# A change to a kernel

A Trainium2 kernel in Tile. Each change is traced through the code before it is run; then its result is given, and at the end why.

## The reference

~~~python
import numpy as np
import jax
import jax.numpy as jnp
def _softmax(x, axis=-1):
    return jax.nn.softmax(x, axis=axis)
def _gelu(x):
    return jax.nn.gelu(x, approximate=True)
def _silu(x):
    return jax.nn.silu(x)
def _sigmoid(x):
    return jax.nn.sigmoid(x)
def _layernorm(x, axis=-1, eps=1e-05):
    m = jnp.mean(x, axis=axis, keepdims=True)
    v = jnp.var(x, axis=axis, keepdims=True)
    return (x - m) / jnp.sqrt(v + eps)
def _scatter_add(tgt, idx, src, axis=0):
    return tgt.at[idx].add(src)
def _segment_sum(src, seg, n):
    return jax.ops.segment_sum(src, seg, n)
kernel_name = 'mk_flamingo_gated_d1_seqx_r4_717db2'
def setup_inputs(seed: int=0):
    np.random.seed(seed)
    _w = jnp.asarray
    def _rec_inputs():
        import jax
        import jax.numpy as jnp
        _rk = jax.random.key(seed)
        x = -0.0002928 + 1 * jax.random.normal(jax.random.fold_in(_rk, 1), (4, 1024, 256), jnp.float32)
        _lenS = 1024 - jax.random.randint(jax.random.fold_in(_rk, 7), (4,), 0, max(1, 1024 // 4) + 1, jnp.int32)
        _lenS2 = 64 - jax.random.randint(jax.random.fold_in(_rk, 8), (4,), 0, max(1, 64 // 4) + 1, jnp.int32)
        _ctx_1024P = jax.random.normal(jax.random.fold_in(_rk, 11), (4, 16, 256), jnp.float32)
        _ctx_1024c = jax.random.dirichlet(jax.random.fold_in(_rk, 511), 0.3 * jnp.ones((16,), jnp.float32), (4, 64))
        _ctx_1024t = jnp.einsum('bsk,bkd->bsd', _ctx_1024c, _ctx_1024P)
        _ctx_1024t = _ctx_1024t * jax.lax.rsqrt(jnp.mean(jnp.square(_ctx_1024t)) + 1e-12) * 0.953939
        ctx_1024 = -1.39393e-06 + 0.999914 * (_ctx_1024t + 0.3 * jax.random.normal(jax.random.fold_in(_rk, 611), (4, 64, 256), jnp.float32))
        _g = jax.random.normal(jax.random.fold_in(_rk, 9001), (2, 1), jnp.float32)
        _g = jnp.sign(_g) * jnp.maximum(jnp.abs(_g), 1.0) + (_g == 0) * 1.0
        g_xattn = _g[0]
        g_ffn = _g[1]
        return (x, ctx_1024, g_xattn, g_ffn)
    x, ctx_1024, g_xattn, g_ffn = _rec_inputs()
    def _L0_xattn_setup():
        import jax, jax.numpy as jnp
        import numpy as np
        B, L, D_MODEL = (2, 512, 256)
        N_HEADS, D_K = (16, 64)
        key = jax.random.key(seed)
        ks = jax.random.split(key, 8)
        std = float(np.sqrt(2.0 / (D_MODEL + D_K)))
        std_p = float(np.sqrt(1.0 / (N_HEADS * D_K)))
        return {'q': jax.random.normal(ks[0], (B, L, D_MODEL), jnp.float32), 'k': jax.random.normal(ks[1], (B, L, D_MODEL), jnp.float32), 'v': jax.random.normal(ks[2], (B, L, D_MODEL), jnp.float32), 'w_qs': jax.random.normal(ks[3], (N_HEADS, D_MODEL, D_K), jnp.float32) * std, 'w_ks': jax.random.normal(ks[4], (N_HEADS, D_MODEL, D_K), jnp.float32) * std, 'w_vs': jax.random.normal(ks[5], (N_HEADS, D_MODEL, D_K), jnp.float32) * std, 'w_proj': jax.random.normal(ks[6], (D_MODEL, N_HEADS * D_K), jnp.float32) * std_p, 'b_proj': jnp.zeros((D_MODEL,), jnp.float32)}
    _L0_xattn_all = _L0_xattn_setup()
    _L0_xattn_in = {k: v for k, v in _L0_xattn_all.items() if k in ('w_qs', 'w_ks', 'w_vs', 'w_proj', 'b_proj')}
    del _L0_xattn_all
    def _L0_ffn_setup():
        import jax, jax.numpy as jnp
        import numpy as np
        K = 2
        key = jax.random.key(seed)
        k1, k2, k3, k4 = jax.random.split(key, 4)
        B, S, D, E, F = (2, 256, 256, 8, 1024)
        x = jax.random.normal(k1, (B, S, D), dtype=jnp.float32)
        gate_w = jax.random.normal(k2, (E, D), dtype=jnp.float32) * (1.0 / np.sqrt(D))
        w1 = jax.random.normal(k3, (E, D, F), dtype=jnp.float32) * (1.0 / np.sqrt(D))
        w2 = jax.random.normal(k4, (E, F, D), dtype=jnp.float32) * (1.0 / np.sqrt(F))
        return {'x': x, 'gate_w': gate_w, 'w1': w1, 'w2': w2}
    _L0_ffn_all = _L0_ffn_setup()
    _L0_ffn_in = {k: v for k, v in _L0_ffn_all.items() if k in ('gate_w', 'w1', 'w2')}
    del _L0_ffn_all
    return {'x': x, 'ctx_1024': ctx_1024, 'g_xattn': g_xattn, 'g_ffn': g_ffn, 'L0_xattn_w_qs': _L0_xattn_in['w_qs'], 'L0_xattn_w_ks': _L0_xattn_in['w_ks'], 'L0_xattn_w_vs': _L0_xattn_in['w_vs'], 'L0_xattn_w_proj': _L0_xattn_in['w_proj'], 'L0_xattn_b_proj': _L0_xattn_in['b_proj'], 'L0_ffn_gate_w': _L0_ffn_in['gate_w'], 'L0_ffn_w1': _L0_ffn_in['w1'], 'L0_ffn_w2': _L0_ffn_in['w2']}
def reference(x, ctx_1024, g_xattn, g_ffn, L0_xattn_w_qs, L0_xattn_w_ks, L0_xattn_w_vs, L0_xattn_w_proj, L0_xattn_b_proj, L0_ffn_gate_w, L0_ffn_w1, L0_ffn_w2):
    import jax
    import jax.numpy as jnp
    def _L0_xattn_ref(q, k, v, w_qs, w_ks, w_vs, w_proj, b_proj):
        import jax, jax.numpy as jnp
        import numpy as np
        B, L, D_MODEL = (2, 512, 256)
        N_HEADS, D_K = (16, 64)
        qh = jnp.einsum('bld,hdk->hblk', q, w_qs)
        kh = jnp.einsum('bld,hdk->hblk', k, w_ks)
        vh = jnp.einsum('bld,hdk->hblk', v, w_vs)
        attn = jax.nn.softmax(jnp.einsum('hblk,hbmk->hblm', qh, kh), axis=-1)
        out = jnp.einsum('hblm,hbmk->hblk', attn, vh) * qh
        out = out.transpose(1, 2, 0, 3).reshape(q.shape[0], q.shape[1], -1)
        return out @ w_proj.T + b_proj
    def _L0_ffn_ref(x, gate_w, w1, w2):
        import jax, jax.numpy as jnp
        import numpy as np
        K = 2
        D = x.shape[-1]
        xt = x.reshape(-1, D)
        T = xt.shape[0]
        E = gate_w.shape[0]
        logits = jnp.einsum('td,ed->te', xt, gate_w)
        w_topk, sel = jax.lax.top_k(logits, K)
        w_topk = jax.nn.softmax(w_topk.astype(jnp.float32), axis=-1).astype(x.dtype)
        combine = jnp.zeros((T, E), dtype=x.dtype)
        combine = combine.at[jnp.arange(T)[:, None], sel].add(w_topk)
        h = jax.nn.silu(jnp.einsum('td,edf->tef', xt, w1))
        y = jnp.einsum('tef,efd->ted', h, w2)
        out = jnp.einsum('ted,te->td', y, combine)
        return out.reshape(x.shape)
    x = x + jnp.tanh(g_xattn[0]) * _L0_xattn_ref(_layernorm(x, axis=-1), ctx_1024, ctx_1024, L0_xattn_w_qs, L0_xattn_w_ks, L0_xattn_w_vs, L0_xattn_w_proj, L0_xattn_b_proj)
    x = x + jnp.tanh(g_ffn[0]) * _L0_ffn_ref(_layernorm(x, axis=-1), L0_ffn_gate_w, L0_ffn_w1, L0_ffn_w2)
    return x
_drawn_inputs = setup_inputs
def setup_inputs(seed=0):
    import zlib
    import numpy as np
    out = dict(_drawn_inputs(seed))
    spreads = {'L0_xattn_b_proj': (0.0, 0.1)}
    factors = {}
    for name, (base, spread) in spreads.items():
        noise = np.random.default_rng([zlib.crc32(name.encode()), seed]).standard_normal(out[name].shape)
        drawn = base * np.exp(spread * noise) if base else spread * noise
        out[name] = jnp.asarray(drawn.astype(out[name].dtype))
    for name, factor in factors.items():
        out[name] = (out[name] * factor).astype(out[name].dtype)
    return out
~~~

## The kernel

This version passes the check below. Parts that the changes do not touch are left out, as marked.

~~~python
from contextlib import ExitStack, nullcontext
import concourse.bass as bass
import concourse.tile as tile
from concourse import mybir
from concourse._compat import with_exitstack
from concourse.masks import make_identity
F32 = mybir.dt.float32
I32 = mybir.dt.int32
AF = mybir.ActivationFunctionType
ALU = mybir.AluOpType
AX = mybir.AxisListType
PSUM = bass.MemoryType.PSUM
P = 128
EPS = 1e-5
NOWHERE = 1 << 20
@with_exitstack
def kernel_body(
    ctx: ExitStack,
    tc: tile.TileContext,
    x: bass.AP,
    context: bass.AP,
    g_xattn: bass.AP,
# ... lines 23 to 32 left out
):
    nc = tc.nc
    B, L, D = x.shape
    M = context.shape[1]
    H, _, DK = w_qs.shape
    E, _, F = w1.shape
    assert (D, M, DK, H % 2, F % P) == (256, 64, 64, 0, 0)
    T = 4
    G = T * P
    NG = B * L // G
    GB = L // G
    NP = H // 2
    NC = D // P
    NF = F // P
    N = B * L
    S = 2 * P
    NS = (2 * N + E * (S - 1)) // S
    SPARE = NS - 2 * N // S
    HG = NG // 2
    NA = -(-(2 * HG * G - E * (S - 1)) // S)
    NB = NS - NA
    NW = 8
    OFTEN, RARELY = 21, 23
    BEHIND = 12 * S
    Q = 32
    RW = D + 8
    const = ctx.enter_context(tc.tile_pool(name="const", bufs=1))
    blocks = ctx.enter_context(tc.tile_pool(name="blocks", bufs=1))
    shares = {"group": 8, "weight": 7, "hidden": 2}
    soft = ctx.enter_context(tc.tile_pool(name="soft", bufs=2))
    npool = ctx.enter_context(tc.tile_pool(name="n", bufs=3))
    rows = ctx.enter_context(tc.tile_pool(name="rows", bufs=2))
    work = ctx.enter_context(tc.tile_pool(name="work", bufs=3))
    routed = ctx.enter_context(tc.tile_pool(name="routed", bufs=6))
    small = ctx.enter_context(tc.tile_pool(name="small", bufs=3))
    ps2 = ctx.enter_context(tc.tile_pool(name="ps2", bufs=2, space=PSUM))
    ps1 = ctx.enter_context(tc.tile_pool(name="ps1", bufs=4, space=PSUM))
    def block(shape, name, share):
        return blocks.tile(shape, F32, tag=share, bufs=shares[share], name=name)
    def bank(name, spare=False):
        if spare:
            return ps2.tile([P, 2, 512], F32, tag="ps2", name=name)[:, 0]
        return ps1.tile([P, 512], F32, tag="ps1", name=name)
    xf = x.rearrange("b l d -> (b l) d").rearrange("(g t p) d -> g p t d", p=P, t=T)
    of = out.rearrange("b l d -> (b l) d").rearrange("(g t p) d -> g p t d", p=P, t=T)
    ctx_sb = soft.tile([P, NC, D], F32, tag="pr", name="ctx_sb")
# ... lines 79 to 81 left out
    dram = ctx.enter_context(tc.tile_pool(name="dram", bufs=1, space=bass.MemoryType.DRAM))
    table_rows = E * N + BEHIND
    table = dram.tile([table_rows, RW], F32, tag="table", name="table")
    outf = out.rearrange("b l d -> (b l) d")
    kept = [const.tile([P, T * RW], F32, tag=f"x{g}", name=f"x{g}") for g in range(NG)]
# ... lines 87 to 90 left out
    def later(load):
        for first in first_loads:
            tc.add_manual_dep(
                load.ins,
                first.ins.name,
                mybir.DependencyInfo(mybir.DependencyClass.Sync, mybir.DependencyReason.DATA),
                reason="in turn",
            )
        return load
    def load_heads(w, name, queues, share, heads_of):
        t = block([P, NC, H, DK], name, share)
        def load(heads):
            return [
                later(
                    queue.dma_start(
                        t[:, c, heads], w[heads, c * P : (c + 1) * P, :].rearrange("h p k -> p h k")
                    )
                )
                for c, queue in enumerate(queues)
            ]
# ... lines 111 to 115 left out
    wk, _ = next(load_wk)
# ... lines 117 to 125 left out
    ((wv, _),) = load_heads(w_vs, "wv", (nc.sync, nc.sync), "hidden", [slice(0, H)])
    bias = const.tile([P, D], F32, tag="bias", name="bias")
    nc.sync.dma_start(bias, b_proj.partition_broadcast(P))
    tg = const.tile([P, 2], F32, tag="tg", name="tg")
    nc.sync.dma_start(tg[:, 0:1], g_xattn.partition_broadcast(P))
    nc.sync.dma_start(tg[:, 1:2], g_ffn.partition_broadcast(P))
    W = P // T
    gw = const.tile([P, NC, W], F32, tag="gw", name="gw")
# ... lines 134 to 142 left out
    ident = const.tile([P, P], F32, tag="ident", name="ident")
# ... lines 144 to 146 left out
    eps = const.tile([P, 1], F32, tag="eps", name="eps")
    nc.vector.memset(eps, EPS)
    before = const.tile([P, E, E], F32, tag="before", name="before")
# ... lines 150 to 152 left out
    earlier = const.tile([P, P], F32, tag="earlier", name="earlier")
# ... lines 154 to 157 left out
    ones = const.tile([P, P], F32, tag="ones", name="ones")
    nc.gpsimd.memset(ones, 1.0)
    start_row = const.tile([P, E], F32, tag="start_row", name="start_row")
    nc.gpsimd.iota(start_row, pattern=[[N, E]], base=0, channel_multiplier=0, allow_small_or_imprecise_dtypes=True)
    token = const.tile([P, N // P], I32, tag="token", name="token")
    nc.gpsimd.iota(token, pattern=[[P, N // P]], base=0, channel_multiplier=1)
    edge = const.tile([1, N // P], F32, tag="edge", name="edge")
    nc.gpsimd.iota(edge, pattern=[[P, N // P]], base=0, channel_multiplier=0, allow_small_or_imprecise_dtypes=True)
    slot_no = const.tile([1, NB], F32, tag="slot_no", name="slot_no")
    nc.gpsimd.iota(slot_no, pattern=[[1, NB]], base=0, channel_multiplier=0, allow_small_or_imprecise_dtypes=True)
    next_expert = const.tile([1, 2 * E], F32, tag="next_expert", name="next_expert")
    nc.vector.memset(next_expert, 1.0)
    nc.vector.memset(next_expert[:, E - 1 : E], 1.0 - E)
    taken = const.tile([P, E], F32, tag="taken", name="taken")
# ... lines 172 to 177 left out
    empty = const.tile([P, RW], F32, tag="empty", name="empty")
# ... lines 179 to 182 left out
    def apart(tensor, dma, part=None, behind=()):
        writers = [writer for name in behind for writer in written[name]]
        tc.declare_no_dep(dma.ins, group=tensor, keep=writers, reason="different rows")
        tc.add_to_no_dep_group(tensor, dma.ins)
        for writer in writers:
            tc.add_manual_dep(
                dma.ins,
                writer.name,
                mybir.DependencyInfo(mybir.DependencyClass.Sync, mybir.DependencyReason.DATA),
                reason="rows of the part",
            )
        if part:
            written.setdefault(part, []).append(dma.ins)
    def clear(i, n):
        r = table_rows // P // n
        apart(
            "table",
            nc.sync.dma_start(
                table.rearrange("(i p r) w -> i p r w", p=P, r=r)[i],
                empty.unsqueeze(1).to_broadcast([P, r, RW]),
            ),
            "cleared",
        )
    def ln_stats(groups, name):
        n = len(groups) * T
        mv = small.tile([P, n, 2], F32, tag="mv", name=f"mv_{name}")
        for i in range(n):
            st = small.tile([P, 6], F32, tag="st", name=f"st_{name}_{i}")
# ... lines 211 to 214 left out
        rstd = small.tile([P, n, 1], F32, tag="rstd", name=f"rstd_{name}")
# ... lines 216 to 218 left out
    def ln_norm(g, stats, name):
        mv, rstd = stats[g]
        nT[g] = npool.tile([P, NC, G], F32, tag="nT", name=f"nT_{name}_{g}")
        first = g == 0 and name == "a"
# ... lines 223 to 225 left out
        elif first:
            keep = npool.tile([P, T, D], F32, tag="nT", name=f"keep_{name}_{g}")
        pt = [bank(f"pt_{name}_{g}_{c}", first) for c in range(NC)]
        for t in range(T):
            xn = keep[:, t, :] if keep is not None else work.tile([P, D], F32, tag="xn", name=f"xn_{name}_{g}_{t}")
# ... lines 231 to 241 left out
    def add_bias(g):
        nc.gpsimd.tensor_tensor(
            xg[g], xg[g], bias.unsqueeze(1).to_broadcast([P, T, D]), ALU.add
        )
    def transposed_context():
# ... lines 247 to 254 left out
        ctxT = npool.tile([P, NC, B * M], F32, tag="nT", name="ctxT")
# ... lines 256 to 280 left out
    def values(ctxT):
        n = 512 // P
        for b0 in range(0, B, 2):
            for p0 in range(0, NP, n):
# ... lines 285 to 302 left out
                yield
    def halves(name, share="group"):
        return [block([P, NP // 2, G], f"{name}_{i}", share) for i in range(2)]
    def of_pair(t, p):
        return t[p // (NP // 2)][:, p % (NP // 2), :]
    def queries(g, qT, pairs):
        for p in pairs:
            pq = bank(f"pq_{g}_{p}")
            for c in range(NC):
                nc.tensor.matmul(
                    pq,
                    wq[:, c, p * P : (p + 1) * P],
                    nT[g][:, c, :],
                    start=(c == 0),
                    stop=(c == NC - 1),
                )
            nc.scalar.copy(of_pair(qT, p), pq)
    newest = []
    def probabilities(g, t, qT):
        sc = ps2.tile([P, NP // 2, 2, 2, M], F32, tag="ps2", name=f"sc_{g}_{t}")
# ... lines 323 to 331 left out
        mx = small.tile([P, H], F32, tag="mx", name=f"mx_{g}_{t}")
        nc.vector.tensor_reduce(mx, scv, AX.X, ALU.max)
        pr = soft.tile([P, H, M], F32, tag="pr", name=f"pr_{g}_{t}")
# ... lines 335 to 338 left out
        sm = small.tile([P, H], F32, tag="sm", name=f"sm_{g}_{t}")
# ... lines 340 to 344 left out
        return pr
    def transpose_probabilities(g, t, pr, aT):
        prv = pr.rearrange("p (i j) m -> p i (j m)", j=2)
        n = 512 // P
        for p0 in range(0, NP, n):
            pt = bank(f"pa_{g}_{t}_{p0}")
            for i in range(n):
                nc.tensor.transpose(pt[:, i * P : (i + 1) * P], prv[:, p0 + i, :], ident)
            nc.scalar.copy(
                aT[p0 // n][:, :, t * P : (t + 1) * P], pt.rearrange("p (i q) -> p i q", i=n)
            )
# ... lines 356 to 387 left out
    R = GB * T
    def scores_of(shape, name):
        return small.tile([P] + shape, F32, tag=name.split("_")[0], bufs=1, name=name)
    def logits(g, lg):
# ... lines 392 to 401 left out
        lT = work.tile([P, D], F32, tag="xn", name=f"lT_{g}")[:, :P]
# ... lines 403 to 405 left out
        first = g % GB * T
# ... lines 407 to 409 left out
    def route(lg, name):
        cmp = soft.tile([P, 2, R, E, E], F32, tag="pr", name=f"cmp_{name}")
        ahead, same = cmp[:, 0], cmp[:, 1]
        shape = [P, R, E, E]
        other = lg.unsqueeze(2).to_broadcast(shape)
# ... lines 415 to 436 left out
        weight = scores_of([R, E], f"weight_{name}")
# ... lines 438 to 441 left out
    def place(groups, routing, name):
        rank, weight, chosen, prior = routing
        pr = bank(f"prow_{name}")[:, : R * E]
# ... lines 445 to 453 left out
        of_choice = soft.tile([P, 2, 2, R, E], F32, tag="pr", name=f"of_choice_{name}")
# ... lines 455 to 457 left out
        found = small.tile([P, 2, 2, R], F32, tag="found", bufs=1, name=f"found_{name}")
        nc.vector.tensor_reduce(found, of_choice, AX.X, ALU.add)
        to_row = routed.tile([P, 2, R], I32, tag="to_row", bufs=B, name=f"to_row_{name}")
# ... lines 461 to 464 left out
        return to_row, found
    def weigh(groups, places):
        _, found = places
        for i, g in enumerate(groups):
            for k in range(2):
                w = (D + 3, 0)[k]
                nc.vector.tensor_copy(
                    wider_rows[g][:, :, w : w + 1], found[:, k, 1, i * T : (i + 1) * T].unsqueeze(2)
                )
    def enter(groups, places, k, tiles):
        to_row, _ = places
        part = (slice(2, D + 4), slice(0, D + 2))[k]
# ... lines 477 to 488 left out
    def counts(name):
        pn = bank(f"pn_{name}")[:, :E]
        nc.tensor.matmul(pn, ones, taken, start=True, stop=True)
        count = const.tile([1, E], F32, tag=f"count_{name}", name=f"count_{name}")
        nc.vector.tensor_copy(count, pn[0:1, :])
        return count
    def edges_past(count, step, n, op, name, lowest=0):
        e = count.shape[1]
        full = soft.tile([1, e, n], F32, tag="pr", name=f"full_{name}")
        nc.vector.tensor_tensor(
            full,
            count.unsqueeze(2).to_broadcast([1, e, n]),
            edge[:, lowest : lowest + (n - 1) * step + 1 : step].unsqueeze(1).to_broadcast([1, e, n]),
            op,
        )
        past = const.tile([1, e], F32, tag=f"past_{name}", name=f"past_{name}")
        nc.vector.tensor_reduce(past, full, AX.X, ALU.add)
        return past
    def sum_before(slots, name):
        terms = soft.tile([1, E, E], F32, tag="pr", name=f"terms_{name}")
        nc.vector.tensor_tensor(
            terms, before[0:1], slots.unsqueeze(1).to_broadcast([1, E, E]), ALU.mult
        )
        total = const.tile([1, E], F32, tag=f"total_{name}", name=f"total_{name}")
        nc.vector.tensor_reduce(total, terms, AX.X, ALU.add)
        return total
    def vector(shape, name):
        return const.tile([1] + shape, F32, tag=name, name=name)
    def units_past(n, end, name):
        e = end.shape[1]
        past = soft.tile([1, 2, n, e], F32, tag="pr", name=f"behind_{name}")
        nc.vector.tensor_tensor(
            past[:, 0],
            slot_no[:, :n].unsqueeze(2).to_broadcast([1, n, e]),
            end.unsqueeze(1).to_broadcast([1, n, e]),
            ALU.is_ge,
        )
        return past
    def sum_of_past(past, steps, out):
        n, e = past.shape[2:]
        nc.vector.tensor_tensor(
            past[:, 1], past[:, 0], steps.unsqueeze(1).to_broadcast([1, n, e]), ALU.mult
        )
        nc.vector.tensor_reduce(out, past[:, 1], AX.X, ALU.add)
    def early_table():
        count = counts("a")
        nc.vector.tensor_scalar(count, count, -float(S), None, ALU.add)
        slots = edges_past(count, 2, N // S, ALU.is_ge, "a")
        left = sum_before(slots, "a")
        nc.vector.tensor_scalar(left, left, -1.0, float(NA), ALU.mult, ALU.add)
        nc.vector.tensor_scalar(left, left, 0.0, None, ALU.max)
        nc.vector.tensor_tensor(slots, slots, left, ALU.min)
        end = sum_before(slots, "end_a")
        nc.vector.tensor_tensor(end, end, slots, ALU.add)
        skip = vector([E], "skip_a")
        nc.vector.tensor_scalar(skip, slots, -float(S), float(N), ALU.mult, ALU.add)
        past = units_past(NA, end, "a")
        where = vector([2, NA], "where_a")
        nc.vector.tensor_reduce(where[:, 0], past[:, 0], AX.X, ALU.add)
        nc.vector.tensor_scalar(where[:, 0], where[:, 0], float(E - 1), None, ALU.min)
        sum_of_past(past, skip, where[:, 1])
        nc.vector.scalar_tensor_tensor(
            where[:, 1], slot_no[:, :NA], float(S), where[:, 1], ALU.mult, ALU.add
        )
        table = const.tile([1, 2, NA], I32, tag="table_a", name="table_a")
        nc.vector.tensor_copy(table, where)
        return table, slots
    def late_table(done):
        count = counts("b")
        blocks = edges_past(count, 1, N // P, ALU.is_gt, "blocks")
        pairs = edges_past(count, 2, N // S, ALU.is_gt, "pairs")
        nc.vector.tensor_tensor(pairs, pairs, done, ALU.subtract)
        nc.vector.scalar_tensor_tensor(blocks, done, -2.0, blocks, ALU.mult, ALU.add)
        odd = vector([E], "odd")
        nc.vector.scalar_tensor_tensor(odd, pairs, 2.0, blocks, ALU.mult, ALU.subtract)
        whole = vector([E], "whole")
        nc.vector.tensor_tensor(whole, pairs, odd, ALU.subtract)
        units = vector([2, E], "units")
        wide, other = units[:, 0], units[:, 1]
        nc.vector.tensor_tensor(wide, odd, whole, ALU.min)
        nc.vector.tensor_tensor(whole, whole, wide, ALU.subtract)
        nc.vector.scalar_tensor_tensor(other, wide, -2.0, pairs, ALU.mult, ALU.add)
        left = vector([1], "left")
        nc.vector.tensor_reduce(left, wide, AX.X, ALU.add)
        nc.vector.tensor_scalar(left, left, -float(P), float(P * NW), ALU.mult, ALU.add)
        room = edges_past(left, 2, NW // 2, ALU.is_ge, "room", 2)
        nc.vector.tensor_scalar(whole, whole, float(P), None, ALU.mult)
        twos = edges_past(whole, 3, N // S // 3, ALU.is_ge, "twos", 3)
        fit = sum_before(twos, "twos")
        nc.vector.tensor_scalar(fit, fit, -1.0, room, ALU.mult, ALU.add)
        nc.vector.tensor_scalar(fit, fit, 0.0, None, ALU.max)
        nc.vector.tensor_tensor(twos, twos, fit, ALU.min)
        nc.vector.scalar_tensor_tensor(wide, twos, 2.0, wide, ALU.mult, ALU.add)
        nc.vector.scalar_tensor_tensor(other, twos, -3.0, other, ALU.mult, ALU.add)
        start = vector([2 * E + 1], "start")
        nc.vector.scalar_tensor_tensor(start[:, :E], done, float(S), start_row[0:1], ALU.mult, ALU.add)
# ... lines 585 to 588 left out
        skip = vector([2 * E], "skip")
        nc.vector.tensor_tensor(skip, start[:, 1:], start[:, : 2 * E], ALU.subtract)
        flat = units.rearrange("o k e -> o (k e)")
        nc.vector.scalar_tensor_tensor(skip, flat, -float(S), skip, ALU.mult, ALU.add)
        nc.vector.scalar_tensor_tensor(skip[:, :E], wide, -float(P), skip[:, :E], ALU.mult, ALU.add)
        end = vector([2, E], "end")
        nc.vector.tensor_tensor(end[:, 0], sum_before(wide, "wide"), wide, ALU.add)
        nc.vector.tensor_tensor(end[:, 1], sum_before(other, "other"), other, ALU.add)
        n_wide = end[:, 0, E - 1 :]
        nc.vector.tensor_scalar(end[:, 1], end[:, 1], n_wide, None, ALU.add)
        in_use = const.tile([1, 1], I32, tag="in_use", name="in_use")
        nc.vector.tensor_copy(in_use, end[:, 1, E - 1 :])
        past = units_past(NB, end.rearrange("o k e -> o (k e)"), "b")
        where = vector([3, NB], "where_b")
        sum_of_past(past, next_expert, where[:, 0])
        nc.vector.tensor_scalar(where[:, 0], where[:, 0], float(E - 1), None, ALU.min)
        sum_of_past(past, skip, where[:, 1])
        nc.vector.tensor_scalar(where[:, 1], where[:, 1], start[:, 0:1], None, ALU.add)
        nc.vector.scalar_tensor_tensor(where[:, 1], slot_no, float(S), where[:, 1], ALU.mult, ALU.add)
        nc.vector.tensor_scalar(where[:, 2], slot_no, n_wide, float(P), ALU.min, ALU.mult)
        nc.vector.tensor_tensor(where[:, 1], where[:, 1], where[:, 2], ALU.add)
        nc.vector.tensor_scalar(where[:, 2], where[:, 1], float(S - E * N), None, ALU.add)
        wider = vector([NB], "wider")
        nc.vector.tensor_scalar(wider, slot_no, n_wide, None, ALU.is_lt)
        nc.vector.tensor_tensor(where[:, 2], where[:, 2], wider, ALU.mult)
        nc.vector.tensor_scalar(where[:, 2], where[:, 2], float(E * N), None, ALU.add)
        table = const.tile([1, 3, NB], I32, tag="table_b", name="table_b")
        nc.vector.tensor_copy(table, where)
        return table, in_use
    flat = [t[:, : T * D].rearrange("p (t d) -> p t d", d=D) for t in kept]
    inputs = [flat[g][:, i : i + 2] for i in (0, 2) for g in range(HG - 1)], flat[HG:] + flat[2:HG]
    outputs = [
        [flat[HG - 1][:, t] for t in range(T)],
        [flat[0][:, t] for t in range(T)] + [flat[1][:, t] for t in range(2)],
    ]
    def places(s):
        w = s - NA
        n = 3 if is_wide(s) else 2
        late, per_slot = (0, 2) if w < 0 else (1, 3)
        at = s if w < 0 else w
        xin = inputs[late][at % len(inputs[late])][:, :n]
        return xin, [outputs[late][s % 2 * per_slot + t] for t in range(n)]
    issued = []
    def tokens_of(s):
        return HG * G if s < NA else N
    def is_wide(s):
        return NA <= s < NA + NW
    def number(s, row, top):
        of, i = (tables[0], s) if s < NA else (tables[1], s - NA)
        _, values = nc.values_load_multi_w_load_instructions(
            of[0:1, row, i : i + 1],
            engines=[mybir.EngineType.SP],
            min_val=0,
            max_val=top,
            bass_reorder=False,
        )
        return values[0]
    def behind_loads():
        return tc.issue_after(issued[-1]) if issued else nullcontext()
    def load_tokens(s):
        blocks = 3 if is_wide(s) else 2
        ids = routed.tile([P, 3, 2, 2], F32, tag="ids", name=f"ids_{s}")[:, :blocks]
        xin, acc = places(s)
        parts = [(1, 0, 2), (2, 2, 3)][: blocks - 1]
        behind = ["cleared", "table0"] if s < NA else ["cleared", "table0", "table1"]
        assert entered >= (HG if s < NA else NG) * T * 2
        for row, first, last in parts:
            n = (last - first) * P
            with behind_loads():
                r = number(s, row, table_rows - n)
            of = table[bass.ds(r, n), :]
            load = nc.sync.dma_start(
                ids[:, first:last, 0], of[:, 0:2].rearrange("(t p) c -> p t c", p=P)
            )
            apart("table", load, behind=behind)
            with tc.issue_after(load.ins):
                load = nc.sync.dma_start(
                    ids[:, first:last, 1], of[:, D + 2 : D + 4].rearrange("(t p) c -> p t c", p=P)
                )
            apart("table", load, behind=behind)
            for c in range(P // Q):
                with tc.issue_after(load.ins):
                    load = nc.sync.dma_start(
                        xin[c * Q : (c + 1) * Q, first:last].rearrange("j t (i w) -> j (t i) w", w=D // 4),
                        of[:, 2 + c * (D // 4) : 2 + (c + 1) * (D // 4)].rearrange("(i j) w -> j i w", j=Q),
                    )
                apart("table", load, behind=behind)
            issued[:] = [load.ins]
        return ids, xin, acc
    def load_weights(s):
        with behind_loads():
            e = number(s, 0, E - 1)
        w = s - NA
        share = "weight" if s < NA or w % 2 == 0 else "group"
        a = block([P, NC, F], f"w1_{s}", share)
        nc.sync.dma_start(a, w1[bass.ds(e, 1)].rearrange("o (p c) f -> p (o c) f", p=P))
        b = block([P, NF, D], f"w2_{s}", share)
        issued[:] = [
            nc.sync.dma_start(b, w2[bass.ds(e, 1)].rearrange("o (c p) d -> p (o c) d", p=P)).ins
        ]
        return a, b
    def behind_softmax():
        return tc.issue_after(newest[0]) if newest else nullcontext()
    def transposed(s, xin):
        blocks = xin.shape[1]
        pool, tag = (rows, "xT") if blocks == 2 else (npool, "nT")
        xT = pool.tile([P, NC, blocks * P], F32, tag=tag, name=f"xT_{s}")
        nc.vector.transpose(
            xT.rearrange("p c (i j) -> p i c j", j=Q),
            xin.rearrange("p t (i m c) -> p (t i) c m", c=NC, m=Q),
        )
        return xT
    def hidden(s, a, xT):
        n = xT.shape[2]
        if is_wide(s):
            share = "hidden" if (s - NA) % 2 == 0 else "group"
            hT = [block([P, NF // 2, n], f"hT_{s}_{i}", share) for i in range(2)]
        else:
            hT = [block([P, NF, n], f"hT_{s}", "hidden")]
        per_tile = NF // len(hT)
        step = 4 if attention_ends and not is_wide(s) else 2
        for f0 in range(0, NF, step):
            if not attention_ends:
                ph = bank(f"ph_{s}_{f0}").rearrange("p (i n) -> p i n", i=2)
            elif is_wide(s):
                ph = ps2.tile([P, 2, 512], F32, tag="ps2", name=f"ph_{s}_{f0}")[:, :, :n]
            else:
                ph = ps2.tile([P, step, n], F32, tag="ps2", name=f"ph_{s}_{f0}")
            for i in range(step):
                f = f0 + i
                for c in range(NC):
                    nc.tensor.matmul(
                        ph[:, i, :],
                        a[:, c, f * P : (f + 1) * P],
                        xT[:, c, :],
                        start=(c == 0),
                        stop=(c == NC - 1),
                    )
            f1 = f0 % per_tile
            nc.scalar.activation(hT[f0 // per_tile][:, f1 : f1 + step, :], ph, AF.Silu)
            yield hT
    attention_ends = False
    def combine(s, ids, b, y, acc, hT):
        blocks = ids.shape[1]
        n = tokens_of(s)
        of_rows = ids.bitcast(I32)
        nc.vector.tensor_tensor(
            of_rows[:, :, 0, 1:2], of_rows[:, :, 0, 1:2], of_rows[:, :, 1, 0:1], ALU.min
        )
        nc.vector.tensor_tensor(ids[:, :, 0, 0:1], ids[:, :, 0, 0:1], ids[:, :, 1, 1:2], ALU.add)
        behind = [f"slot{s - 1}"] if s else ["out0"]
        if s == NA:
            behind.append("out1")
        for t in range(blocks):
            with behind_softmax():
                gather = nc.gpsimd.indirect_dma_start(
                    out=acc[t],
                    out_offset=None,
                    in_=outf[:n],
                    in_offset=bass.IndirectOffsetOnAxis(ap=of_rows[:, t, 0, 1:2], axis=0),
                    bounds_check=n - 1,
                    oob_is_err=False,
                )
            apart("out", gather, behind=behind)
        if attention_ends:
            py = [bank(f"py_{s}_{t}")[:, :D] for t in range(blocks)]
        else:
            both = bank(f"py_{s}").rearrange("p (t d) -> p t d", d=D)
            py = [both[:, t, :] for t in range(blocks)]
        def add(t):
            nc.vector.tensor_scalar(y[:, t], py[t], ids[:, t, 0, 0:1], None, ALU.mult)
            with behind_softmax():
                nc.gpsimd.tensor_tensor(acc[t], acc[t], y[:, t], ALU.add)
                scatter = nc.gpsimd.indirect_dma_start(
                    out=outf[:n],
                    out_offset=bass.IndirectOffsetOnAxis(ap=of_rows[:, t, 0, 1:2], axis=0),
                    in_=acc[t],
                    in_offset=None,
                    bounds_check=n - 1,
                    oob_is_err=False,
                )
            apart("out", scatter, f"slot{s}")
        each = attention_ends
        per_tile = NF // len(hT)
        for t in range(blocks):
            for f in range(NF):
                nc.tensor.matmul(
                    py[t],
                    hT[f // per_tile][:, f % per_tile, t * P : (t + 1) * P],
                    b[:, f, :],
                    start=(f == 0),
                    stop=(f == NF - 1),
                )
            if each:
                add(t)
            yield
        if not each:
            for t in range(blocks):
                add(t)
    tables = []
    def run_slots(slots):
        ahead = 3
        issued.clear()
        tokens, weights = {}, {}
        def load(s):
            if s in slots:
                weights[s] = load_weights(s)
        def load_next(s):
            if s in slots:
                tokens[s] = load_tokens(s)
        for s in slots[:ahead]:
            load(s)
            load_next(s)
        load_next(slots[0] + ahead)
        yield
        yield
        xT = transposed(slots[0], tokens[slots[0]][1])
        yield
        pending = None
        for s in slots:
            a, b = weights.pop(s)
            ids, xin, acc = tokens.pop(s)
            if s == slots[-1] and pending:
                yield from combine(*pending)
                pending = None
            for hT in hidden(s, a, xT):
                yield
            if s + 1 in slots:
                xT = transposed(s + 1, tokens[s + 1][1])
                yield
            if pending:
                yield from combine(*pending)
            pending = (s, ids, b, xin, acc, hT)
            load(s + ahead)
            load_next(s + ahead + 1)
        yield from combine(*pending)
    ctxT = transposed_context()
    pending_keys = keys(ctxT)
    stats = ln_stats([0], "a0")
    next(pending_keys)
    next(pending_keys)
    next(pending_keys)
# ... lines 831 to 835 left out
    def finish(g, step):
        qT, aT = held[g]
        if step == 1:
            attend(g, range(NP // 2, NP), qT, aT)
        elif step >= 2:
            project(g, qT, (step - 2) * 2)
    def leave(g):
        apart("out", nc.scalar.dma_start(of[g], xg[g]), f"out{g // HG}")
    second = {}
    entered = 0
    done = in_use = None
    def after(g, step):
        nonlocal entered
# ... lines 849 to 861 left out
        if step >= 4:
            if step == 4:
                weigh(groups, second["places"])
            first, last = min(6 * (step - 4), 2 * R), min(6 * (step - 3), 2 * R)
            with behind_softmax():
                for i in range(first, last):
                    enter(groups, second["places"], i // R, [i % R])
            entered += last - first
    def placing(g):
        nonlocal done, in_use
        second["places"] = place(list(range(g - GB + 1, g + 1)), second["routing"], f"{g}")
        if g == HG - 1:
            of_slots, done = early_table()
            tables.append(of_slots)
        elif g == NG - 1:
            of_slots, in_use = late_table(done)
            tables.append(of_slots)
    slots = run_slots(range(NA + OFTEN))
    pieces = {HG + 2: (0, 0, 1, 1), HG + 3: (3, 3, 2, 2), HG + 4: (3, 3, 3, 3)}
    last = None
    assert B * (H // 8) == 2 * T
    parts = [
# ... lines 884 to 892 left out
    for g in range(NG + 1):
        attention_ends = g == NG
        if g < NG:
            qT, aT = qTs[g], halves(f"aT_{g}", "hidden" if g % 2 and g + 1 < NG else "group")
            held[g] = (qT, aT)
        for h in parts[g]:
            if h == len(qTs):
                qTs.append(halves(f"qT_{h}"))
        for t in range(T):
            if t == 0 and g >= 2:
                leave(g - 2)
            if g < NG:
                pr = probabilities(g, t, qT)
            if last:
                transpose_probabilities(*last)
            b = (g - GB - 1) // GB
            ends, behind = b * GB + GB - 1, (g - GB - 1) % GB * T + t if b >= 0 else -1
            if behind == T:
                placing(ends)
            if g and t == 1:
                attend(g - 1, range(NP // 2), *held[g - 1])
            for h, pairs in parts[g].items():
                queries(h, qTs[h], pairs[t])
            if 0 <= g - 1 < NG:
                finish(g - 1, t)
            last = (g, t, pr, aT) if g < NG else None
            if g == 0:
                for _ in range(value_parts[t]):
                    next(pending_values)
            if behind >= 0:
                after(ends, behind)
            if g == 0 and t == 1:
                tc.keep_in_program_order(nc.scalar.activation(tg, tg, AF.Tanh))
                tc.keep_in_program_order(
                    nc.gpsimd.tensor_scalar(bias, bias, tg[:, 0:1], None, ALU.mult)
                )
                for h in range(2):
                    add_bias(h)
            if g + 2 < NG:
                if t == 0 and (g + 2) % GB == 0:
                    stats = ln_stats(list(range(g + 2, g + 2 + GB)), f"a{g + 2}")
                elif t == 2:
# ... lines 935 to 945 left out
        for _ in range((1, 1, 1, 2, 1, 1, 1, 1)[step]):
            next(slots)
    for _ in slots:
        pass
    newest.clear()
    _, used = nc.values_load_multi_w_load_instructions(
        in_use[0:1, 0:1], min_val=0, max_val=NB, bass_reorder=False
    )
    with tc.If(used[0] > OFTEN):
        for _ in run_slots(range(NA + OFTEN, NA + RARELY)):
# ... lines 956 to 959 left out
_INS = [
# ... lines 961 to 963 left out
_TRANSPOSED = {"L0_xattn_w_proj", "L0_ffn_gate_w"}
_OUTS = [((4, 1024, 256), "float32")]
def kernel(**inputs):
# ... lines 967 to 973 left out
    for name in _INS:
# ... lines 975 to 977 left out
        args.append(nc.dram_tensor(f"in_{name}_dram", a.shape, _mybir.dt.from_np(a.dtype), kind="ExternalInput").ap())
    for i, (shape, dtype) in enumerate(_OUTS):
        dt = _mybir.dt.from_np(_np.dtype(dtype))
        args.append(nc.dram_tensor(f"out_{i}_dram", shape, dt, kind="ExternalOutput").ap())
# ... lines 982 to 986 left out
~~~

## The check

Each version is built for the chip and then run in the instruction-level simulator with its race detector on. The run must end, and the outputs must be finite and agree with the reference within bounds. A version can fail by a data race, a semaphore race, a deadlock, NaN or inf, wrong values, a read of memory that it has not written, or a refusal by the build. The simulator fills memory that was never written with NaN and refuses most reads of bytes that still belong to an earlier tile. Tile gives a tile its slot at its first write; tiles of one tag take their slots in the order in which the code first writes them, while other ready work may be reordered; a deadlock over slots is found when the kernel is built.

## Change 1, to the kernel above

~~~diff
--- before.py
+++ after.py
@@ -617,17 +617,9 @@
         return table, in_use
     flat = [t[:, : T * D].rearrange("p (t d) -> p t d", d=D) for t in kept]
     inputs = [flat[g][:, i : i + 2] for i in (0, 2) for g in range(HG - 1)], flat[HG:] + flat[2:HG]
-    outputs = [
-        [flat[HG - 1][:, t] for t in range(T)],
-        [flat[0][:, t] for t in range(T)] + [flat[1][:, t] for t in range(2)],
-    ]
     def places(s):
-        w = s - NA
-        n = 3 if is_wide(s) else 2
-        late, per_slot = (0, 2) if w < 0 else (1, 3)
-        at = s if w < 0 else w
-        xin = inputs[late][at % len(inputs[late])][:, :n]
-        return xin, [outputs[late][s % 2 * per_slot + t] for t in range(n)]
+        late, at = (0, s) if s < NA else (1, s - NA)
+        return inputs[late][at % len(inputs[late])][:, : 3 if is_wide(s) else 2]
     issued = []
     def tokens_of(s):
         return HG * G if s < NA else N
@@ -648,7 +640,7 @@
     def load_tokens(s):
         blocks = 3 if is_wide(s) else 2
         ids = routed.tile([P, 3, 2, 2], F32, tag="ids", name=f"ids_{s}")[:, :blocks]
-        xin, acc = places(s)
+        xin = places(s)
         parts = [(1, 0, 2), (2, 2, 3)][: blocks - 1]
         behind = ["cleared", "table0"] if s < NA else ["cleared", "table0", "table1"]
         assert entered >= (HG if s < NA else NG) * T * 2
@@ -674,7 +666,7 @@
                     )
                 apart("table", load, behind=behind)
             issued[:] = [load.ins]
-        return ids, xin, acc
+        return ids, xin
     def load_weights(s):
         with behind_loads():
             e = number(s, 0, E - 1)
@@ -727,8 +719,138 @@
             f1 = f0 % per_tile
             nc.scalar.activation(hT[f0 // per_tile][:, f1 : f1 + step, :], ph, AF.Silu)
             yield hT
+    def first_by_quarters(s):
+        return s == NA + 0
+        return is_wide(s)
+    def first_sums(s, a, xT):
+        half = NF // 2 * P
+        sa = block([P, 4, half], f"sa_{s}", "group")
+        w = [[a[:, c, f * half : (f + 1) * half] for c in range(NC)] for f in range(2)]
+        h = xT.shape[2] // 2
+        sx = kept[s % 2][:, : 4 * h].rearrange("p (q n) -> p q n", n=h)
+        x = [[xT[:, c, t * h : (t + 1) * h] for t in range(2)] for c in range(NC)]
+        for engine, out_, in0, in1, op in (
+            (nc.gpsimd, sa[:, 0], w[1][0], w[1][1], ALU.add),
+            (nc.gpsimd, sa[:, 1], sa[:, 0], w[0][0], ALU.subtract),
+            (nc.gpsimd, sa[:, 2], w[0][0], w[1][0], ALU.subtract),
+            (nc.gpsimd, sa[:, 3], w[0][1], sa[:, 1], ALU.subtract),
+            (nc.vector, sx[:, 0], x[0][1], x[0][0], ALU.subtract),
+            (nc.vector, sx[:, 1], x[1][1], sx[:, 0], ALU.subtract),
+            (nc.vector, sx[:, 2], x[1][1], x[0][1], ALU.subtract),
+            (nc.vector, sx[:, 3], x[1][0], sx[:, 1], ALU.subtract),
+        ):
+            engine.tensor_tensor(out_, in0, in1, op)
+        return w, x, sa, sx
+    def hidden_by_quarters(s, n, sums):
+        w, x, sa, sx = sums
+        h = n // 2
+        if is_wide(s):
+            share = "hidden" if (s - NA) % 2 == 0 else "group"
+            hT = [block([P, NF // 2, n], f"hT_{s}_{i}", share) for i in range(2)]
+            halves_of = hT
+        else:
+            hT = [block([P, NF, n], f"hT_{s}", "hidden")]
+            halves_of = [hT[0][:, i * NF // 2 : (i + 1) * NF // 2] for i in range(2)]
+        per = 512 // h
+        for f0 in range(0, NF // 2, per):
+            banks = [ps2.tile([P, 2, 512], F32, tag="ps2", name=f"ph_{s}_{f0}_{i}") for i in range(2)]
+            q = [banks[i // 2][:, i % 2, : per * h].rearrange("p (f n) -> p f n", n=h) for i in range(4)]
+            u = soft.tile([P, 2, per * h], F32, tag="pr", name=f"u_{s}_{f0}")
+            u2, u3 = (u[:, i].rearrange("p (f n) -> p f n", n=h) for i in range(2))
+            to = [[halves_of[f][:, f0 : f0 + per, t * h : (t + 1) * h] for t in range(2)] for f in range(2)]
+            def product(to, left, right, onto=False):
+                for f in range(per):
+                    nc.tensor.matmul(
+                        to[:, f, :],
+                        left[:, (f0 + f) * P : (f0 + f + 1) * P],
+                        right,
+                        start=not onto and f == 0,
+                        stop=True,
+                        skip_group_check=onto or f > 0,
+                    )
+            def plus(to, of, other):
+                nc.vector.tensor_tensor(to, of, other, ALU.add)
+            def leave_hidden(f, t, of=None):
+                nc.scalar.activation(to[f][t], to[f][t] if of is None else of, AF.Silu)
+            product(q[0], w[0][0], x[0][0])
+            nc.scalar.copy(u2, q[0])
+            product(q[1], sa[:, 1], sx[:, 1])
+            plus(u2, q[1], u2)
+            product(q[2], sa[:, 2], sx[:, 2])
+            plus(u3, q[2], u2)
+            product(q[3], sa[:, 0], sx[:, 0])
+            plus(to[1][1], q[3], u3)
+            leave_hidden(1, 1)
+            product(q[0], w[0][1], x[1][0], True)
+            leave_hidden(0, 0, q[0])
+            product(q[2], w[1][1], sx[:, 3], True)
+            plus(to[1][0], q[2], u2)
+            leave_hidden(1, 0)
+            product(q[3], sa[:, 3], x[1][1], True)
+            plus(to[0][1], q[3], u2)
+            leave_hidden(0, 1)
+            yield hT
     attention_ends = False
-    def combine(s, ids, b, y, acc, hT):
+    def by_quarters(s):
+        return NA <= s < NA + OFTEN - 2
+    def quarter_sums(s, b, hT):
+        half = [hT[0][:, : NF // 2], hT[0][:, NF // 2 :]] if len(hT) == 1 else hT
+        h = [[half[f][:, :, t * P : (t + 1) * P] for f in range(2)] for t in range(2)]
+        w = [[b[:, f * NF // 2 : (f + 1) * NF // 2, d * P : (d + 1) * P] for d in range(2)] for f in range(2)]
+        sh = block([P, 4, NF // 2, P], f"sh_{s}", "weight")
+        sw = block([P, 4, NF // 2, P], f"sw_{s}", "weight")
+        for out_, in0, in1, op in (
+            (sh[:, 0], h[1][0], h[1][1], ALU.add),
+            (sh[:, 1], sh[:, 0], h[0][0], ALU.subtract),
+            (sh[:, 2], h[0][0], h[1][0], ALU.subtract),
+            (sh[:, 3], h[0][1], sh[:, 1], ALU.subtract),
+            (sw[:, 0], w[0][1], w[0][0], ALU.subtract),
+            (sw[:, 1], w[1][1], sw[:, 0], ALU.subtract),
+            (sw[:, 2], w[1][1], w[0][1], ALU.subtract),
+            (sw[:, 3], w[1][0], sw[:, 1], ALU.subtract),
+        ):
+            nc.vector.tensor_tensor(out_, in0, in1, op)
+        return h, w, sh, sw
+    def pair_of_blocks(s, ids, y, sums, scatter):
+        h, w, sh, sw = sums
+        weight = [ids[:, t, 0, 0:1] for t in range(2)]
+        scaled = [work.tile([P, D], F32, tag="xn", name=f"q_{s}_{i}") for i in range(2)]
+        plain, other = (t.rearrange("p (t d) -> p t d", d=P) for t in scaled)
+        out_of = [[y[:, t, d * P : (d + 1) * P] for d in range(2)] for t in range(2)]
+        def product(to, left, right, onto=False):
+            for f in range(NF // 2):
+                nc.tensor.matmul(
+                    to,
+                    left[:, f, :],
+                    right[:, f, :],
+                    start=not onto and f == 0,
+                    stop=f == NF // 2 - 1,
+                    skip_group_check=onto,
+                )
+        def weighted(to, of, t, plus):
+            nc.vector.scalar_tensor_tensor(to, of, weight[t], plus, ALU.mult, ALU.add)
+        q = [bank(f"q_{s}_{i}")[:, :P] for i in range(4)]
+        product(q[0], h[0][0], w[0][0])
+        for t in range(2):
+            nc.scalar.activation(plain[:, t], q[0], AF.Copy, scale=weight[t])
+        product(q[1], sh[:, 1], sw[:, 1])
+        for t in range(2):
+            weighted(plain[:, t], q[1], t, plain[:, t])
+        product(q[2], sh[:, 2], sw[:, 2])
+        weighted(other[:, 1], q[2], 1, plain[:, 1])
+        product(q[3], sh[:, 0], sw[:, 0])
+        weighted(out_of[1][1], q[3], 1, other[:, 1])
+        yield
+        product(q[0], h[0][1], w[1][0], True)
+        nc.scalar.activation(out_of[0][0], q[0], AF.Copy, scale=weight[0])
+        product(q[2], h[1][1], sw[:, 3], True)
+        weighted(out_of[1][0], q[2], 1, plain[:, 1])
+        scatter(1)
+        product(q[3], sh[:, 3], w[1][1], True)
+        weighted(out_of[0][1], q[3], 0, plain[:, 0])
+        scatter(0)
+        yield
+    def combine(s, ids, b, y, hT, sums):
         blocks = ids.shape[1]
         n = tokens_of(s)
         of_rows = ids.bitcast(I32)
@@ -739,38 +861,33 @@
         behind = [f"slot{s - 1}"] if s else ["out0"]
         if s == NA:
             behind.append("out1")
-        for t in range(blocks):
+        def scatter(t):
             with behind_softmax():
-                gather = nc.gpsimd.indirect_dma_start(
-                    out=acc[t],
-                    out_offset=None,
-                    in_=outf[:n],
-                    in_offset=bass.IndirectOffsetOnAxis(ap=of_rows[:, t, 0, 1:2], axis=0),
+                rows_added = nc.gpsimd.indirect_dma_start(
+                    out=outf[:n],
+                    out_offset=bass.IndirectOffsetOnAxis(ap=of_rows[:, t, 0, 1:2], axis=0),
+                    in_=y[:, t],
+                    in_offset=None,
                     bounds_check=n - 1,
                     oob_is_err=False,
-                )
-            apart("out", gather, behind=behind)
+                    compute_op=ALU.add,
+                )
+            apart("out", rows_added, f"slot{s}", behind=behind)
+        def add(t):
+            nc.vector.tensor_scalar(y[:, t], py[t], ids[:, t, 0, 0:1], None, ALU.mult)
+            scatter(t)
+        each = attention_ends
+        per_tile = NF // len(hT)
+        alone = range(blocks)
+        if sums:
+            yield from pair_of_blocks(s, ids, y, sums, scatter)
+            alone = range(2, blocks)
         if attention_ends:
-            py = [bank(f"py_{s}_{t}")[:, :D] for t in range(blocks)]
+            py = {t: bank(f"py_{s}_{t}")[:, :D] for t in alone}
         else:
             both = bank(f"py_{s}").rearrange("p (t d) -> p t d", d=D)
             py = [both[:, t, :] for t in range(blocks)]
-        def add(t):
-            nc.vector.tensor_scalar(y[:, t], py[t], ids[:, t, 0, 0:1], None, ALU.mult)
-            with behind_softmax():
-                nc.gpsimd.tensor_tensor(acc[t], acc[t], y[:, t], ALU.add)
-                scatter = nc.gpsimd.indirect_dma_start(
-                    out=outf[:n],
-                    out_offset=bass.IndirectOffsetOnAxis(ap=of_rows[:, t, 0, 1:2], axis=0),
-                    in_=acc[t],
-                    in_offset=None,
-                    bounds_check=n - 1,
-                    oob_is_err=False,
-                )
-            apart("out", scatter, f"slot{s}")
-        each = attention_ends
-        per_tile = NF // len(hT)
-        for t in range(blocks):
+        for t in alone:
             for f in range(NF):
                 nc.tensor.matmul(
                     py[t],
@@ -804,21 +921,24 @@
         yield
         xT = transposed(slots[0], tokens[slots[0]][1])
         yield
-        pending = None
+        pending = first = None
         for s in slots:
             a, b = weights.pop(s)
-            ids, xin, acc = tokens.pop(s)
+            ids, xin = tokens.pop(s)
             if s == slots[-1] and pending:
                 yield from combine(*pending)
                 pending = None
-            for hT in hidden(s, a, xT):
+            for hT in hidden_by_quarters(s, xT.shape[2], first) if first else hidden(s, a, xT):
                 yield
+            first = None
             if s + 1 in slots:
                 xT = transposed(s + 1, tokens[s + 1][1])
+                if first_by_quarters(s + 1):
+                    first = first_sums(s + 1, weights[s + 1][0], xT)
                 yield
             if pending:
                 yield from combine(*pending)
-            pending = (s, ids, b, xin, acc, hT)
+            pending = (s, ids, b, xin, hT, quarter_sums(s, b, hT) if by_quarters(s) else None)
             load(s + ahead)
             load_next(s + ahead + 1)
         yield from combine(*pending)
~~~

### Trace

1. The diff, hunk by hunk.
 - `outputs` and `acc` go; `places(s)` returns only `xin`, a view of a `kept` tile.
 - `load_tokens` returns `ids, xin`.
 - `first_by_quarters` is true for slot `NA` only. `first_sums` writes `sa` (tag "group") and `sx`, a view of `kept[s % 2]`. `hidden_by_quarters` uses both "ps2" tiles and a "pr" tile `u`.
 - `by_quarters` covers `NA <= s < NA + OFTEN - 2`. `quarter_sums` takes `sh` and `sw` (tag "weight"). `pair_of_blocks` uses four "ps1" banks and two "xn" tiles.
 - `combine` drops the gather and the Pool add; the scatter accumulates into `outf`.
 - `run_slots` calls `first_sums` right after `transposed(s + 1, ...)` and `quarter_sums` when `pending` is set.

2. Constants. `N = 4096`, `S = 256`, `HG = 4`, `E*(S-1) = 2040`. `NS = 10232 // 256 = 39`. `NA` is the ceiling of (4096 - 2040)/256 = 8.03, so 9; `NB = 30`. The main run is `range(30)`. Slots 9 to 16 are wide, quarters in the second layer cover 9 to 27, and quarters in the first layer cover slot 9 alone.

3. The scatter. Two accumulating DMAs on the same output rows would lose an addition. Is slot s ordered after slot s-1? `behind = [f"slot{s - 1}"] if s else ["out0"]` is now passed to the scatter's `apart`, which adds Sync edges to every recorded writer, and slot 9 adds "out1". Within one slot the blocks hold different entries of one expert, so no token repeats among the real rows. The chain closes this. The value sent is now the weighted product without the old row, which is what an accumulating transfer needs. The Trainium skill ties accumulation during a DMA to the GpSimd queue, and this one is issued by `nc.gpsimd`.

4. Algebra of the first layer. With A = `w` and B = `x`, `sa` holds S1 = A21+A22, S2 = S1-A11, S3 = A11-A21, S4 = A12-S2. `sx` holds T1 = B12-B11, T2 = B22-T1, T3 = B22-B12, T4 = B21-T2. Then `u2` = A11B11+S2T2, `u3` = `u2`+S3T3, C22 = `u3`+S1T1. `q[2]` gains A22T4 and `u2` gives C21; `q[3]` gains S4B22 and `u2` gives C12; `q[0]` gains A12B21 and gives C11. The formulas are right, provided `sa` and `sx` still hold those sums when read.

5. Accumulation bits. For slot 9, `h = 192`, `per = 2`, 384 columns of a 512-column bank. `start` is set only for f = 0, clearing the bank's bits; f = 1 finds them clear and overwrites. The `onto` products find them set and add. Each of the four quarters has its own bank. In `pair_of_blocks` each `q` has its own bank too, and f = 0 alone starts. Both are sound.

6. Slots of the tags. `load_tokens(9)` asserts that every entry has been made, so slot 9 runs past the attention's groups. "weight" at slot 10 holds `a`, `b` of 11, `sh`, `sw` of 10, and `a`, `b` of 13: six of seven. At slot 11 `sh` and `sw` of 10 have had their readers in `combine(10)`, issued before `quarter_sums(11)`. `sa` is 4 * 512 * 4 = 8 KiB, the size of a `w1` block, in "group", whose attention users are past. No cycle shows.

7. Operands. The Pool sums read and write SBUF only. Each VectorE instruction on a `q` takes one PSUM input, the other operand being SBUF. All PSUM data is fp32. `scale=weight[t]` is a [P, 1] operand of ACTIVATE. Nothing here is illegal by the printed rules.

8. Who else owns the bytes of `sx`? `sx = kept[s % 2][:, : 4 * h]` with s = 9 and h = 192 is `kept[1]`, columns 0 to 767. It fits, since a kept tile has 4 * 264 = 1056 columns. The late inputs are `flat[4]` to `flat[7]`, then `flat[2]` and `flat[3]`, so no late slot lands in `kept[1]`. The early list, however, is g0, g1, g2 at i = 0, then g0, g1, g2 at i = 2. Slot 7 takes index 7 % 6 = 1, which is `flat[1][:, 0:2]`, or `kept[1]` columns 0 to 511. Is slot 7 finished with them when the sums are written?

9. The loop at s = 8. On entry `pending` is slot 7. The order is `hidden(8, ...)`; `xT = transposed(9, ...)`; `first = first_sums(9, ...)`, which writes `kept[1]` columns 0 to 767; `yield`; then `yield from combine(*pending)` for slot 7. The early flush `s == slots[-1]` applies only at 29.

10. `combine(7)` has `y = xin` of slot 7, from `pending = (s, ids, b, xin, hT, ...)`. Slot 7 has no quarter sums, so each of its two blocks runs `nc.vector.tensor_scalar(y[:, t], py[t], ids[:, t, 0, 0:1], None, ALU.mult)`. These write `kept[1]` columns 0 to 255 and 256 to 511, after the sums in program order.

11. The read comes at s = 9: `hidden_by_quarters` multiplies by `sx[:, 1]` (columns 192 to 383), `sx[:, 2]` (384 to 575), `sx[:, 0]` (0 to 191) and `sx[:, 3]` (576 to 767). The first two, in the order of quarters, are wholly slot 7's weighted outputs, the third is so up to column 511, and only the fourth survives. Can a schedule restore them? Both writes and the reads are through one tile, so the tracked write-after-write and read-after-write dependencies hold the code's order. `sums` are not recomputed. The corruption is therefore ordered and sure, not a race.

12. Effect. U2, U3 and S1T1 enter three of the four quarters of slot 9's hidden layer; only C11 escapes. The foreign data are written and finite, so no unwritten read or NaN follows. Slot 9 is the first late slot, with up to 384 entries, and its wrong rows are added into `outf`.

13. The remaining places. `combine(8)` uses `flat[2]`, outside `sx`. Slot 4's `flat[1][:, 2:4]` was scattered from before and its reads precede the sums in the code. The `late_table` lines left out affect only how slot 9 is filled. Forecast: the kernel should build and run to its end, with the tokens of slot 9 receiving finite but wrong expert outputs, because slot 7's result overwrites `sx` before it is used.

Verdict before the run: it gives wrong values (chance of passing: 4 in 100).

### Result

The version gave wrong values.

~~~text
output 0 (4, 1024, 256): relative error 7.114e-02 (under 2e-2 is asked for); farthest at (2, 483, 70): -3.4289655685424805 for -0.32484468817710876
~~~

## Trying a fix

Steps 8 to 11 name the fault; the relative error of 7.114e-02 at (2, 483, 70) is its effect. `sx` needs columns that no pending slot still writes: `kept[0]`, whose last user, slot 6, is combined at s = 7, before `first_sums(9)`.

~~~diff
--- before.py
+++ after.py
@@ -728,5 +728,5 @@
         w = [[a[:, c, f * half : (f + 1) * half] for c in range(NC)] for f in range(2)]
         h = xT.shape[2] // 2
-        sx = kept[s % 2][:, : 4 * h].rearrange("p (q n) -> p q n", n=h)
+        sx = kept[(s + 1) % 2][:, : 4 * h].rearrange("p (q n) -> p q n", n=h)
         x = [[xT[:, c, t * h : (t + 1) * h] for t in range(2)] for c in range(NC)]
         for engine, out_, in0, in1, op in (
~~~

For slot 9 the view becomes columns 0 to 767 of `kept[0]`, used early by slots 0, 3 and 6 only; no late input lies there. The sums now wait for slot 6's scatters, already issued, so no cycle is expected, and the space is unchanged. The remaining risk is a second value fault hidden behind the first, but the quarter formulas and accumulation bits check out, so a pass is likely. Chance of passing: 90 in 100.

The patched version passed the check.

The run confirms the patch as a cure for the check; nothing ran on a chip. The move keeps every part of the change. One reading is off: "the relative error of 7.114e-02 at (2, 483, 70)" joins two facts, since the message gives that error for output 0 and names the index as its farthest element. That this row went through slot 9 is likely, not shown. That slot 6 is the last user of `kept[0]` is read from `places`; `xg` and `wider_rows` are made in lines left out, so whether they view that tile cannot be checked in the print.

## Why change 1 failed

The deciding rule comes from the code: a buffer must not be rewritten between its write and its last read by a stage that the pipeline issues in that gap. Before the change slot 9 also borrowed `kept[1]`, through `acc`, but its first write there was the gather in `combine(9)`, issued after `combine(7)`. The overwrite stands in program order through one tile, so a chip would compute wrong sums too (not run).

The trace in hindsight. The forecast was right, and by the real cause. Step 8 asked who else owns `kept[1]`, and steps 9 to 11 decided the case; their slot numbers and column ranges agree with a recount. Step 13 said that the `late_table` lines left out affect only how slot 9 is filled; that rests on lines not printed, `late_table` fills the entries of every late slot and not of slot 9 alone, and the verdict did not need it. The accumulating scatter, the quarter algebra, the accumulation bits and the tag counts of steps 3 to 6 also stand in the patched version, so the check raised nothing against them; that settles nothing about the chip.

To carry over. When a change borrows part of a long-lived tile as scratch in a software-pipelined loop, list every view of that tile and check whether any stage, of an earlier or a later slot, writes the borrowed bytes between the scratch's write and its last read.
